# A change to a kernel

A Trainium2 kernel in Tile for eight cores. Each change is traced through the code before it is run; then its result is given, and at the end why.

## The inputs

From the reference program:

~~~python
kernel_name = 'mk_adj_seq_d2_adj_r2_edc3fb'
~~~

The reference program's inputs, by name, type and shape, before any split over the cores:

~~~text
x: bfloat16 [64, 128, 256]
adj: bfloat16 [64, 128, 128]
L0_gnn_Wq: bfloat16 [256, 256]
L0_gnn_bq: bfloat16 [256]
L0_gnn_Wk: bfloat16 [256, 256]
L0_gnn_bk: bfloat16 [256]
L0_gnn_Wv: bfloat16 [256, 256]
L0_gnn_bv: bfloat16 [256]
L0_gnn_Wo: bfloat16 [256, 256]
L0_gnn_bo: bfloat16 [256]
L0_gnn_g1: bfloat16 [256]
L0_gnn_b1: bfloat16 [256]
L0_gnn_g2: bfloat16 [256]
L0_gnn_b2: bfloat16 [256]
L0_gnn_Wf1: bfloat16 [256, 1024]
L0_gnn_bf1: bfloat16 [1024]
L0_gnn_Wf2: bfloat16 [1024, 256]
L0_gnn_bf2: bfloat16 [256]
L1_gnn_W1: bfloat16 [256, 256]
L1_gnn_a_src1: bfloat16 [8, 32]
L1_gnn_a_dst1: bfloat16 [8, 32]
L1_gnn_g1: bfloat16 [256]
L1_gnn_b1: bfloat16 [256]
L1_gnn_W2: bfloat16 [256, 256]
L1_gnn_a_src2: bfloat16 [1, 256]
L1_gnn_a_dst2: bfloat16 [1, 256]
L1_gnn_g2: bfloat16 [256]
L1_gnn_b2: bfloat16 [256]
~~~

## The kernel

This version passes the check below. Parts that the changes do not touch are left out, as marked.

~~~python
import math
import concourse.bass as bass
import concourse.tile as tile
from concourse import mybir
from concourse.libnrt import PhysicalAddress
from concourse.masks import make_identity
from concourse.replica_groups import get_dma_mask_from_physical, logical_to_physical_core_id
from concourse.kernels.custom_comms.operand import get_peer_info
BF = mybir.dt.bfloat16
F32 = mybir.dt.float32
AF = mybir.ActivationFunctionType
OP = mybir.AluOpType
AX = mybir.AxisListType
ET = mybir.EngineType
EIGHT = ("core_a", "core_b", "hbm")
G = 8
NP = 4
D = 256
H = 8
HD = 32
INV = 1.0 / math.sqrt(HD)
C0 = 0.0
C1 = 0.0
def input_shard_spec():
    return {"x": (EIGHT, None, None), "adj": (EIGHT, None, None)}
def kernel(tc, ins, outs):
# ... lines 27 to 29 left out
    with ExitStack() as ctx:
        ctx.enter_context(nc.allow_low_precision(reason="bf16 activations"))
        ctx.enter_context(nc.allow_non_contiguous_dma(reason="small"))
        cst = ctx.enter_context(tc.tile_pool(name="cst", bufs=1))
        wk = ctx.enter_context(tc.tile_pool(name="wk", bufs=2))
        w4 = ctx.enter_context(tc.tile_pool(name="w4", bufs=4))
        sm = ctx.enter_context(tc.tile_pool(name="sm", bufs=8))
        ps = ctx.enter_context(tc.tile_pool(name="ps", bufs=8, space=bass.MemoryType.PSUM))
        dr = ctx.enter_context(tc.tile_pool(name="dr", bufs=4, space=bass.MemoryType.DRAM))
        def mm():
            return ps.tile([128, 512], F32, name="mm")
        def mmb():
            return ps.tile([128, 1024], BF, name="mm")
        cur = {"load": None, "insts": []}
        NS = mybir.DependencyInfo(mybir.DependencyClass.NoSync, mybir.DependencyReason.DATA)
        def phase(table, after=()):
            ld = nc.scalar.preload_act_table_set(table)
            for i in cur["insts"] + list(after):
                tc.add_manual_dep(ld.ins, i.ins.name, NS, reason="table phase")
            cur["load"], cur["insts"] = ld, []
        def act(**kw):
            i = nc.scalar.activation(**kw)
            if kw["func"] in (AF.Exp, AF.Ln, AF.Gelu):
                tc.add_manual_dep(i.ins, cur["load"].ins.name, NS, reason="table phase")
                cur["insts"].append(i)
            return i
        EXPS, GELU = "natural_log_exp_and_others", "gelu_and_others"
        phase(EXPS)
        res = cst.tile([128, 2, NP * 512], BF, name="res")
        xs = cst.tile([128, G, D], BF, name="xs")
        adjs = cst.tile([128, G, 128], BF, name="adjs")
# ... lines 61 to 66 left out
        for i, ns in enumerate(vecs):
            t = cst.tile([32, 128], BF, name=f"prm{i}")
# ... lines 69 to 75 left out
        def vload(names):
            for n in names:
                i, r = divmod(row[n], 32)
                k = 8 if n == "L0_gnn_bf1" else 2
                nc.scalar.dma_start(out=prms[i][r:r + k, :], in_=ins[n].rearrange("(c p) -> c p", p=128))
        def wload(n, cols, kt=2):
            t = cst.tile([128, kt, cols], BF, name="w_" + n)
            nc.sync.dma_start(out=t[:], in_=ins[n].rearrange("(k p) n -> p k n", p=128))
            return t
# ... lines 85 to 92 left out
        rows = cst.tile([1, 6, 256], BF, name="rows")
# ... lines 94 to 98 left out
        w1x = cst.tile([128, 2, 264], BF, name="w1x")
        nc.sync.dma_start(out=w1x[:, :, 0:256], in_=ins["L1_gnn_W1"].rearrange("(k p) n -> p k n", p=128))
        w2x = cst.tile([128, 2, 257], BF, name="w2x")
        nc.sync.dma_start(out=w2x[:, :, 0:256], in_=ins["L1_gnn_W2"].rearrange("(k p) n -> p k n", p=128))
        nc.sync.dma_start(out=rows[:, 2, :], in_=ins["L1_gnn_a_src1"].rearrange("h k -> (h k)").unsqueeze(0))
        nc.sync.dma_start(out=rows[:, 3, :], in_=ins["L1_gnn_a_dst1"].rearrange("h k -> (h k)").unsqueeze(0))
        nc.sync.dma_start(out=rows[:, 4, :], in_=ins["L1_gnn_a_src2"][:])
        nc.sync.dma_start(out=rows[:, 5, :], in_=ins["L1_gnn_a_dst2"][:])
        ident = cst.tile([128, 128], BF, name="ident")
        make_identity(nc, ident[:])
        ones = cst.tile([128, 128], BF, name="ones")
        nc.gpsimd.memset(ones[:], 1.0)
        eps0 = cst.tile([128, 1], F32, name="eps0")
        nc.gpsimd.memset(eps0[:], 1e-5)
        eps1 = cst.tile([128, 1], F32, name="eps1")
        nc.gpsimd.memset(eps1[:], 1e-6)
        cm0 = cst.tile([128, 1], F32, name="cm0")
        nc.gpsimd.memset(cm0[:], C0 - 1.0)
        cm1 = cst.tile([128, 1], F32, name="cm1")
        nc.gpsimd.memset(cm1[:], C1)
        pc = cst.tile([128, 64], F32, name="pc")
        def col(n, c):
            return pc[:, row[n] + c:row[n] + c + 1]
        def ln_stats(src, n, eps, act=act):
            st = sm.tile([128, n, 6], F32, name="lnst")
            mv = sm.tile([128, n, 2], F32, name="lnmv")
            for i, a in enumerate(src):
                nc.vector.bn_stats(out=st[:, i, :], in_=a)
            for i in range(n):
                nc.vector.bn_aggr(out=mv[:, i, :], in_=st[:, i, :])
            rs = sm.tile([128, n], F32, name="lnrs")
            act(out=rs[:], in_=mv[:, :, 1], func=AF.Ln, bias=eps[:], scale=1.0)
            act(out=rs[:], in_=rs[:], func=AF.Exp, scale=-0.5)
            nm = sm.tile([128, n], F32, name="lnnm")
            nc.vector.scalar_tensor_tensor(out=nm[:], in0=mv[:, :, 0], scalar=-1.0, in1=rs[:], op0=OP.mult, op1=OP.mult)
            return rs, nm
        def ln_steps(src, n, eps):
            st = sm.tile([128, n, 6], F32, name="lnst")
            mv = sm.tile([128, n, 2], F32, name="lnmv")
            yield "V", 0.41 * n
            for i, a in enumerate(src):
                nc.vector.bn_stats(out=st[:, i, :], in_=a)
            for i in range(n):
                nc.vector.bn_aggr(out=mv[:, i, :], in_=st[:, i, :])
            yield "A", 0.45
            rs = sm.tile([128, n], F32, name="lnrs")
            act(out=rs[:], in_=mv[:, :, 1], func=AF.Ln, bias=eps[:], scale=1.0)
            act(out=rs[:], in_=rs[:], func=AF.Exp, scale=-0.5)
            yield "V", 0.08
            nm = sm.tile([128, n], F32, name="lnnm")
            nc.vector.scalar_tensor_tensor(out=nm[:], in0=mv[:, :, 0], scalar=-1.0, in1=rs[:], op0=OP.mult, op1=OP.mult)
            return rs, nm
        def ln_newton(src, n, eps):
            st = sm.tile([128, n, 6], F32, name="lnst")
            mv = sm.tile([128, n, 2], F32, name="lnmv")
            yield "V", 0.41 * n
            for i, a in enumerate(src):
                nc.vector.bn_stats(out=st[:, i, :], in_=a)
            for i in range(n):
                nc.vector.bn_aggr(out=mv[:, i, :], in_=st[:, i, :])
            h = sm.tile([128, n], F32, name="lnh")
            y = sm.tile([128, n], F32, name="lnrs")
            t = sm.tile([128, n], F32, name="lnt")
            nm = sm.tile([128, n], F32, name="lnnm")
            I32 = mybir.dt.int32
            yield "V", 0.07
            nc.vector.tensor_scalar(out=h[:], in0=mv[:, :, 1], scalar1=eps, scalar2=0.5, op0=OP.add, op1=OP.mult)
            yield "V", 0.07
            nc.vector.tensor_scalar(out=y[:].bitcast(I32), in0=h[:].bitcast(I32), scalar1=-0.5, scalar2=float(0x5F3759DF - (1 << 22)), op0=OP.mult, op1=OP.add)
            for _ in range(2):
                yield "V", 0.07
                nc.vector.tensor_tensor(out=t[:], in0=y[:], in1=y[:], op=OP.mult)
                yield "V", 0.07
                nc.vector.tensor_tensor(out=t[:], in0=t[:], in1=h[:], op=OP.mult)
                yield "V", 0.07
                nc.vector.scalar_tensor_tensor(out=y[:], in0=t[:], scalar=-1.5, in1=y[:], op0=OP.add, op1=OP.mult)
            yield "V", 0.08
            nc.vector.scalar_tensor_tensor(out=nm[:], in0=mv[:, :, 0], scalar=-1.0, in1=y[:], op0=OP.mult, op1=OP.mult)
            return y, nm
        def norm_steps(dst, src, rs, nm, n, e):
            for i in range(n):
                yield e, 0.26 if e == "V" else 0.53
                normalize(nc.vector if e == "V" else nc.gpsimd, dst[:, i, :], src(i), rs, nm, i)
        def tr_steps(dst, xn, n, gname, bname, engs):
            pt = []
            last = []
            for c in range(2):
                p_ = yield ("P", 0.11 * n) + (((last[0],),) if last else ())
                if not pt:
                    pt.append(mmb())
                v = pt[0][:].rearrange("p (c t) -> p c t", c=2)
                for i in range(n):
                    nc.tensor.transpose(v[:, c, i * 128:(i + 1) * 128], xn[:, i, c * 128:(c + 1) * 128], ident[:])
                last.append(p_)
            out = []
            for c in range(2):
                o_ = yield ("A" if engs[c] == "a" else "V", (0.32 if engs[c] == "v" else 0.45) if n == 2 else (0.45 if engs[c] == "v" else 0.6), (last[c],))
                affine(engs[c], dst[:, c, :], v[:, c, 0:n * 128], col(gname, c), col(bname, c))
                out.append(o_)
            return out
        def normalize(eng, dst, src, rs, nm, i):
            eng.tensor_scalar(out=dst, in0=src, scalar1=rs[:, i:i + 1], scalar2=nm[:, i:i + 1], op0=OP.mult, op1=OP.add)
        def transpose_affine(dst, xn, n, gname, bname, engs):
            pt = mmb()
            v = pt[:].rearrange("p (c t) -> p c t", c=2)
            for c in range(2):
                for i in range(n):
                    nc.tensor.transpose(v[:, c, i * 128:(i + 1) * 128], xn[:, i, c * 128:(c + 1) * 128], ident[:])
            for c in range(2):
                affine(engs[c], dst[:, c, :], v[:, c, 0:n * 128], col(gname, c), col(bname, c))
        def affine(e, dst, src, sc, bi):
            if e == "a":
                act(out=dst, in_=src, func=AF.Identity, bias=bi, scale=sc if sc is not None else 1.0)
            elif sc is None:
                nc.vector.tensor_scalar(out=dst, in0=src, scalar1=bi, scalar2=None, op0=OP.add)
            else:
                nc.vector.tensor_scalar(out=dst, in0=src, scalar1=sc, scalar2=bi, op0=OP.mult, op1=OP.add)
        def pcols(i):
            ptp = mmb()
            nc.tensor.transpose(ptp[:, 0:32], prms[i][:], ident[0:32, 0:32])
            nc.vector.tensor_copy(out=pc[:, 32 * i:32 * i + 32], in_=ptp[:, 0:32])
        pcols(0)
        qT = cst.tile([128, 2, 1024], BF, name="qT")
        kT = cst.tile([128, 2, 1024], BF, name="kT")
        V = cst.tile([128, G, H, 33], BF, name="V")
        nc.gpsimd.memset(V[:, :, :, 32:33], 1.0)
        m0 = cst.tile([128, G, 128], BF, name="m0")
        m1 = cst.tile([128, G, 128], BF, name="m1")
        bor = cst.tile([128, 256], BF, name="bor")
        bfr = cst.tile([128, 256], BF, name="bfr")
        def l0_proj(q):
            gs = range(4 * q, 4 * q + 4)
            rs, nm = yield from ln_steps([xs[:, g, :] for g in gs], 4, eps0)
            xn = wk.tile([128, 4, D], BF, name="xn")
            yield from norm_steps(xn, lambda i: xs[:, gs[i], :], rs, nm, 4, "V")
            nT = wk.tile([128, 2, 512], BF, name="nT")
# ... lines 235 to 253 left out
        def masks():
# ... lines 255 to 259 left out
            ew = w4.tile([128, 2, G, 128], BF, name="R")
# ... lines 261 to 269 left out
        def rowbias():
            bvB = cst.tile([128, 2, 128], BF, name="bvB")
# ... lines 272 to 284 left out
        def resid(p):
            yield "G", 1.1
            nc.gpsimd.tensor_tensor(out=xb[:, 2 * p:2 * p + 2], in0=xs[:, 2 * p:2 * p + 2], in1=bor[:].unsqueeze(1).to_broadcast([128, 2, D]), op=OP.add)
        rD = cst.tile([128, G, H], F32, name="rD")
        xb = xs
        hid = cst.tile([128, G, D], BF, name="hid")
        hb = hid
        attn = cst.tile([128, G, D], BF, name="attn")
        attT = cst.tile([128, 2, 1024], BF, name="attT")
        Es = {}
        def l0_sc(p):
            g0 = 2 * p
            E = w4.tile([128, 2, 2, 2, 2, 128], BF, name="R")
# ... lines 298 to 312 left out
        def l0_attn(p):
            g0 = 2 * p
            E = Es.pop(p)
# ... lines 316 to 335 left out
            for c in range(2):
                for j in range(2):
                    nc.tensor.transpose(v[:, c, j * 128:(j + 1) * 128], attn[:, g0 + j, c * 128:(c + 1) * 128], ident[:])
            yield ATTT, 0.33 if ATTT == "V" else 0.48
            if ATTT == "V":
                nc.vector.tensor_copy(out=attT[:, :, g0 * 128:(g0 + 2) * 128], in_=v[:, :, 0:256])
            else:
                act(out=attT[:, :, g0 * 128:(g0 + 2) * 128], in_=v[:, :, 0:256], func=AF.Copy)
            yield "P", 0.85
            o = mm()
# ... lines 346 to 348 left out
            yield "V", 0.6
            nc.vector.tensor_tensor(out=hid[:, g0:g0 + 2, :], in0=o[:].rearrange("p (g d) -> p g d", g=2), in1=xb[:, g0:g0 + 2, :], op=OP.add)
        h2T = cst.tile([128, 2, 1024], BF, name="h2T")
        def ffn_ln(p):
            g0 = 2 * p
            hs_ = [hid[:, g0 + j, :] for j in range(2)]
            rs, nm = yield from (ln_newton(hs_, 2, 1e-5) if p in NEWT2 else ln_steps(hs_, 2, eps0))
            xn = w4.tile([128, 2, D], BF, name="xn2")
            yield from norm_steps(xn, lambda j: hid[:, g0 + j, :], rs, nm, 2, NORM2[p])
            yield from tr_steps(h2T[:, :, g0 * 128:(g0 + 2) * 128], xn, 2, "L0_gnn_g2", "L0_gnn_b2", "va")
        def ffn_bias(p):
            g0 = 2 * p
            yield "G", 1.1
            nc.gpsimd.tensor_tensor(out=hb[:, g0:g0 + 2, :], in0=hid[:, g0:g0 + 2, :], in1=bfr[:].unsqueeze(1).to_broadcast([128, 2, D]), op=OP.add)
        gT = cst.tile([128, 8, 1024], BF, name="gT")
        def ffn_up(q):
            sl = slice(512 * q, 512 * q + 512)
            for c in range(8):
                p_ = yield "P", 0.75, ()
                u = mm()
                for k in range(2):
                    nc.tensor.matmul(u[:], lhsT=wf1[:, k, c * 128:(c + 1) * 128], rhs=h2T[:, k, sl], start=k == 0, stop=k == 1)
                yield "A", 0.58, (p_,)
                act(out=gT[:, c, sl], in_=u[:], func=AF.Gelu, bias=pc[:, row["bf1"] + c:row["bf1"] + c + 1])
        x3 = hid
        def ffn_down(p):
            g0 = 2 * p
            for j in range(2):
                for cc_ in range(0, 8, 4):
                    p_ = yield "P", 0.65, ()
                    if j == 0 and cc_ == 0:
                        o = mm()
                    for c in range(cc_, cc_ + 4):
                        nc.tensor.matmul(o[:, j * 256:(j + 1) * 256], lhsT=gT[:, c, (g0 + j) * 128:(g0 + j + 1) * 128], rhs=wf2[:, c, :], start=c == 0, stop=c == 7)
            yield "V", 0.6, (p_,)
            nc.vector.tensor_tensor(out=x3[:, g0:g0 + 2, :], in0=o[:].rearrange("p (g d) -> p g d", g=2), in1=hb[:, g0:g0 + 2, :], op=OP.add)
        ws2 = cst.tile([128, 2, 128], BF, name="ws2")
        wst = cst.tile([128, 2, 48], BF, name="wst")
        nc.gpsimd.memset(wst[:], 0.0)
        blk = cst.tile([48, 8, 128], BF, name="blk")
        sel = cst.tile([48, 8, 128], BF, name="sel")
# ... lines 390 to 392 left out
        abs_ = cst.tile([128, 4, 256], BF, name="abs")
        def l1_weights():
# ... lines 395 to 400 left out
            tmp = w4.tile([128, 4, 2, 256], BF, name="R")
            red = cst.tile([128, 2, 2, 8], F32, name="wred")
            red2 = cst.tile([128, 2, 2], F32, name="wred2")
# ... lines 404 to 413 left out
            yield "G", 0.5
            nc.gpsimd.tensor_copy(out=w1x[:, :, 256:264], in_=red[:, 1])
            for o in (0, 32):
                nc.gpsimd.tensor_copy(out=wst[:, :, o:o + 8], in_=red[:, 1])
                nc.gpsimd.tensor_copy(out=wst[:, :, o + 8:o + 16], in_=red[:, 0])
            yield "G", 0.5
            nc.gpsimd.tensor_copy(out=w2x[:, :, 256:257], in_=red2[:, 1].unsqueeze(2))
            for k in range(2):
                nc.gpsimd.tensor_copy(out=ws2[:, k, :], in_=red2[:, 0, k:k + 1].to_broadcast([128, 128]))
        H1 = cst.tile([128, G, H, 33], BF, name="H1")
        H2 = cst.tile([128, G, 257], BF, name="H2")
        x4 = attn
        snd = [cst.tile([128, 512], BF, name=f"snd{p}") for p in range(NP)]
        rts = {}
        nT3 = {}
        def l1_a0(p):
            g0 = 2 * p
            xs_ = [x3[:, g0 + j, :] for j in range(2)]
            rs, nm = yield from (ln_newton(xs_, 2, 1e-6) if p in NEWT3 else ln_steps(xs_, 2, eps1))
            xn = w4.tile([128, 2, D], BF, name="xn3")
            yield from norm_steps(xn, lambda j: x3[:, g0 + j, :], rs, nm, 2, NORM3[p])
            nT = w4.tile([128, 2, 256], BF, name="nT3")
            yield from tr_steps(nT, xn, 2, "L1_gnn_g1", "L1_gnn_b1", TR3)
            nT3[p] = nT
        def l1_a1(p):
            g0 = 2 * p
            nT = nT3[p]
            n_ = ()
            p_ = yield "P", 0.43, n_
            sr = mm()
            for k in range(2):
                nc.tensor.matmul(sr[0:48, 0:256], lhsT=wst[:, k, :], rhs=nT[:, k, :], start=k == 0, stop=k == 1)
            yield "A", 0.27, (p_,)
            rt = w4.tile([48, 256], BF, name="rt")
            act(out=rt[:], in_=sr[0:48, 0:256], func=AF.Copy)
            rts[p] = rt
            for j in range(2):
# ... lines 451 to 459 left out
        def l1_a2(p):
            g0 = 2 * p
            rt = rts[p]
            R = w4.tile([128, 2, 8, 128], BF, name="R")
# ... lines 464 to 483 left out
            for j in range(2):
# ... lines 485 to 491 left out
                rd = sm.tile([128, H], F32, name="rd1")
                nc.vector.reciprocal(out=rd[:], in_=ov[:, :, 32])
                yield "V", 0.34
                t = w4.tile([128, H, HD], BF, name="att1")
                nc.vector.tensor_tensor(out=t[:], in0=ov[:, :, 0:32], in1=rd[:].unsqueeze(2).to_broadcast([128, H, HD]), op=OP.mult)
                yield X4E, 0.63 if X4E == "G" else 0.2
                (nc.gpsimd if X4E == "G" else nc.vector).tensor_tensor(out=x4[:, g, :], in0=t[:].rearrange("p h d -> p (h d)"), in1=x3[:, g, :], op=OP.add)
        def l1_b(p):
            g0 = 2 * p
            rs, nm = yield from ln_steps([x4[:, g0 + j, :] for j in range(2)], 2, eps1)
            xn = w4.tile([128, 2, D], BF, name="xn4")
            yield from norm_steps(xn, lambda j: x4[:, g0 + j, :], rs, nm, 2, NORM4[p])
            nT = w4.tile([128, 2, 256], BF, name="nT4")
# ... lines 505 to 510 left out
            V2 = w4.tile([128, 2, 128], BF, name="V2")
            act(out=V2[:].rearrange("p g n -> p (g n)"), in_=vp[:, 0:256], func=AF.Exp, scale=-0.8)
            A2 = sm.tile([128, 2], F32, name="A2")
            C2 = sm.tile([128, 2], F32, name="C2")
            R = w4.tile([128, 2, 128], BF, name="R2")
# ... lines 516 to 532 left out
            for j in range(2):
# ... lines 534 to 538 left out
                rd = sm.tile([128, 1], F32, name="rd2")
# ... lines 540 to 544 left out
        viol = cst.tile([128, 4], BF, name="viol")
        cnt = cst.tile([128, 4], F32, name="cnt")
        nc.vector.memset(cnt[:], 0.0)
        def guard_weights():
            yield "G", 4.0
            av = adjs[:].rearrange("p g m -> p (g m)")
            far = w4.tile([128, G * 128], BF, name="R")
# ... lines 552 to 554 left out
            mx = cst.tile([128, 1], F32, name="gmx")
# ... lines 556 to 559 left out
            wc = cst.tile([128, 2, 18], BF, name="gwc")
# ... lines 561 to 563 left out
            sq = cst.tile([128, 2, 2, 18], BF, name="gsq")
# ... lines 565 to 573 left out
            bd = cst.tile([1, 3, 18], F32, name="gbd")
# ... lines 575 to 583 left out
        def guard():
            yield "V", 0.6
            dv = rD[:].rearrange("p g h -> p (g h)")
            t0 = cst.tile([128, 64], F32, name="gt0")
# ... lines 588 to 597 left out
            tot = cst.tile([1, 1], F32, name="gtot")
            nc.vector.tensor_reduce(out=tot[:], in_=p2[0:1, 0:4], axis=AX.X, op=OP.add)
            flg = cst.tile([1, 1], mybir.dt.int32, name="flg")
            nc.vector.tensor_scalar(out=flg[:], in0=tot[:], scalar1=0.5, scalar2=None, op0=OP.is_gt)
            gv.append(nc.values_load(flg[0:1, 0:1], min_val=0, max_val=1))
        def guarded():
            with tc.tile_pool(name="sl", bufs=1) as sl:
                with tc.If(gv[0] > 0, preferred_fallthrough_block=False):
                    with tc.For_i(0, G, 1) as g:
                        slow(sl, g)
        joined = cst.tile([128, 1], BF, name="joined")
        nc.gpsimd.memset(res[:, 1, 0:1], 0.0)
        def slow(sl, g):
            A = nc.scalar.activation
            t = bass.ds(g * 128, 128)
            def norm(src, eps, gn, bn):
                rs, nm = ln_stats([src], 1, eps, A)
                xn = sl.tile([128, 1, D], BF, name="s_xn")
                normalize(nc.vector, xn[:, 0, :], src, rs, nm, 0)
                nT = sl.tile([128, 2, 128], BF, name="s_nT")
                transpose_affine(nT, xn, 1, gn, bn, "vv")
                return nT
            def soft(l, a, wgt, out, rhs):
                mx = sm.tile([128, 1], F32, name="s_mx")
                nc.vector.tensor_reduce(out=mx[:], in_=l[:], axis=AX.X, op=OP.max)
                nc.vector.tensor_scalar(out=mx[:], in0=mx[:], scalar1=-1.0, scalar2=None, op0=OP.mult)
                e = sl.tile([128, 128], F32, name="s_e")
                A(out=e[:], in_=l[:], func=AF.Exp, bias=mx[:], scale=1.0)
                z = sm.tile([128, 2], F32, name="s_z")
                nc.vector.tensor_reduce(out=z[:, 0:1], in_=e[:], axis=AX.X, op=OP.add)
                if wgt is not None:
                    nc.vector.tensor_tensor(out=e[:], in0=e[:], in1=wgt, op=OP.mult)
                    nc.vector.tensor_reduce(out=z[:, 1:2], in_=e[:], axis=AX.X, op=OP.add)
                    nc.vector.tensor_scalar(out=z[:, 0:1], in0=z[:, 0:1], scalar1=1e-6, scalar2=None, op0=OP.mult)
                    nc.vector.tensor_tensor(out=z[:, 0:1], in0=z[:, 0:1], in1=z[:, 1:2], op=OP.max)
                nc.vector.reciprocal(out=z[:, 0:1], in_=z[:, 0:1])
                w = sl.tile([128, 128], BF, name="s_w")
                nc.vector.tensor_scalar(out=w[:], in0=e[:], scalar1=z[:, 0:1], scalar2=None, op0=OP.mult)
                pt = mmb()
                nc.tensor.transpose(pt[:, 0:128], w[:], ident[:])
                wT = sl.tile([128, 128], BF, name="s_wT")
                nc.vector.tensor_copy(out=wT[:], in_=pt[:, 0:128])
                n = rhs.shape[-1]
                o = mm()
                nc.tensor.matmul(o[:, 0:n], lhsT=wT[:], rhs=rhs, start=True, stop=True)
                nc.vector.tensor_copy(out=out, in_=o[:, 0:n])
            l = sl.tile([128, 128], F32, name="s_l")
            a2 = sl.tile([128, 128], F32, name="s_a2")
            aw = sl.tile([128, 128], F32, name="s_aw")
            ag_ = sl.tile([128, 128], BF, name="s_ag")
            nc.vector.tensor_copy(out=ag_[:].unsqueeze(1), in_=adjs[:, bass.ds(g, 1), :])
            ag = ag_[:]
            Vg = sl.tile([128, H, 33], BF, name="s_V")
            nc.vector.tensor_copy(out=Vg[:].unsqueeze(1), in_=V[:, bass.ds(g, 1), :, :])
            xg = sl.tile([128, D], BF, name="s_xg")
            nc.vector.tensor_copy(out=xg[:].unsqueeze(1), in_=xb[:, bass.ds(g, 1), :])
            qg = sl.tile([128, 2, 2, 128], BF, name="s_q")
            nc.vector.tensor_copy(out=qg[:, 0], in_=qT[:, :, t])
            nc.vector.tensor_copy(out=qg[:, 1], in_=kT[:, :, t])
            nc.vector.tensor_scalar(out=a2[:], in0=ag, scalar1=2.0, scalar2=-1.0, op0=OP.mult, op1=OP.add)
            nc.vector.tensor_scalar(out=aw[:], in0=ag, scalar1=0.75, scalar2=0.25, op0=OP.mult, op1=OP.add)
            at = sl.tile([128, D], BF, name="s_at")
            for h in range(H):
                rp, c = slice(32 * (h % 4), 32 * (h % 4) + 32), h // 4
                o = mm()
                nc.tensor.matmul(o[:, 0:128], lhsT=qg[rp, 0, c, :], rhs=qg[rp, 1, c, :], start=True, stop=True)
                nc.vector.scalar_tensor_tensor(out=l[:], in0=o[:, 0:128], scalar=INV, in1=a2[:], op0=OP.mult, op1=OP.add)
                soft(l, None, aw[:], at[:, h * 32:(h + 1) * 32], Vg[:, h, 0:32])
            pt = mmb()
            for c in range(2):
                nc.tensor.transpose(pt[:, c * 128:(c + 1) * 128], at[:, c * 128:(c + 1) * 128], ident[:])
            aT = sl.tile([128, 2, 128], BF, name="s_aT")
            nc.vector.tensor_copy(out=aT[:].rearrange("p c n -> p (c n)"), in_=pt[:, 0:256])
            o = mm()
            for k in range(2):
                nc.tensor.matmul(o[:, 0:256], lhsT=aT[:, k, :], rhs=wo[:, k, :], start=k == 0, stop=k == 1)
            hs = sl.tile([128, D], BF, name="s_h")
            nc.vector.tensor_tensor(out=hs[:], in0=o[:, 0:256], in1=xg[:], op=OP.add)
            nT = norm(hs[:], eps0, "L0_gnn_g2", "L0_gnn_b2")
            nc.vector.tensor_tensor(out=hs[:], in0=hs[:], in1=bfr[:], op=OP.add)
            gs = sl.tile([128, 8, 128], BF, name="s_g")
            for c in range(8):
                u = mm()
                for k in range(2):
                    nc.tensor.matmul(u[:, 0:128], lhsT=wf1[:, k, c * 128:(c + 1) * 128], rhs=nT[:, k, :], start=k == 0, stop=k == 1)
                A(out=gs[:, c, :], in_=u[:, 0:128], func=AF.Gelu, bias=pc[:, row["bf1"] + c:row["bf1"] + c + 1])
            o = mm()
            for c in range(8):
                nc.tensor.matmul(o[:, 0:256], lhsT=gs[:, c, :], rhs=wf2[:, c, :], start=c == 0, stop=c == 7)
            nc.vector.tensor_tensor(out=hs[:], in0=o[:, 0:256], in1=hs[:], op=OP.add)
            idf = sl.tile([128, 128], F32, name="s_id")
            nc.vector.tensor_copy(out=idf[:], in_=ident[:])
            def gat(w, src, gn, bn, nh, asrc, adst, dst):
                nT = norm(src, eps1, gn, bn)
                o = mm()
                for k in range(2):
                    nc.tensor.matmul(o[:, 0:256], lhsT=nT[:, k, :], rhs=w[:, k, 0:256], start=k == 0, stop=k == 1)
                hh = sl.tile([128, D], BF, name="s_hh")
                nc.vector.tensor_copy(out=hh[:], in_=o[:, 0:256])
                st = sl.tile([128, 2, nh], F32, name=f"s_st{nh}")
                tb = sl.tile([128, D], F32, name="s_tb")
                for i, av in enumerate((asrc, adst)):
                    nc.vector.tensor_tensor(out=tb[:], in0=o[:, 0:256], in1=av, op=OP.mult)
                    nc.vector.tensor_reduce(out=st[:, i, :], in_=tb[:].rearrange("p (h d) -> p h d", h=nh), axis=AX.X, op=OP.add)
                dd = D // nh
                for h in range(nh):
                    nc.vector.tensor_copy(out=l[:], in_=st[:, 1, h:h + 1].to_broadcast([128, 128]))
                    p = mm()
                    nc.tensor.matmul(p[:, 0:128], lhsT=l[:], rhs=idf[:], start=True, stop=True)
                    u = sl.tile([128, 128], F32, name="s_u")
                    nc.vector.tensor_scalar(out=u[:], in0=p[:, 0:128], scalar1=st[:, 0, h:h + 1], scalar2=None, op0=OP.add)
                    nc.vector.scalar_tensor_tensor(out=u[:], in0=u[:], scalar=0.2, in1=u[:], op0=OP.mult, op1=OP.max)
                    nc.vector.tensor_tensor(out=u[:], in0=u[:], in1=ag, op=OP.add)
                    soft(u, None, None, at[:, h * dd:(h + 1) * dd], hh[:, h * dd:(h + 1) * dd])
                nc.vector.tensor_tensor(out=dst, in0=at[:], in1=src, op=OP.add)
            x4s = sl.tile([128, D], BF, name="s_x4")
            gat(w1x, hs[:], "L1_gnn_g1", "L1_gnn_b1", H, abs_[:, 0, :], abs_[:, 1, :], x4s[:])
            gat(w2x, x4s[:], "L1_gnn_g2", "L1_gnn_b2", 1, abs_[:, 2, :], abs_[:, 3, :], res[:, 1, bass.ds(g * 256, 256)])
        def select(p):
            return nc.vector.tensor_copy(out=snd[p][:].unsqueeze(1), in_=res[:, bass.ds(gv[0], 1), p * 512:(p + 1) * 512])
        ATTT, X4E = "V", "G"
        NORM2, NORM3, NORM4 = "GGVV", "GGGG", "GGGG"
        TR3 = TR4 = "aa"
        NEWT2, NEWT3 = (2, 3), (0, 1)
        START = {"proj0": 2.9, "proj1": 5.0, "masks": 6.5, "rowbias": 7.0, "pcols1": 9.0, "w1": 13.5}
        def one(f, *a, eng="V", cost=0.0):
            def g():
                yield eng, cost
                f(*a)
            return g
        def merge(streams):
            free = {"P": 0.0, "A": 0.0, "V": 0.0, "G": 0.0}
            done, active, waiting = {}, [], list(streams)
            def advance(st):
                try:
                    d = st["g"].send(st["id"])
                except StopIteration:
                    return False
                st["next"] = d
                deps = [st["id"]] if len(d) == 2 else list(d[2])
                st["ready"] = max([st["t0"]] + [st["ops"][x] + (0.06 if st["eng"][x] == d[0] else 0.22) for x in deps if x is not None])
                return True
            def release():
                again = True
                while again:
                    again = False
                    for st in list(waiting):
                        if all(x in done for x in st[4]):
                            waiting.remove(st)
                            o = {"name": st[0], "prio": st[1], "g": st[2](*st[3]), "id": None, "ops": {}, "eng": {}, "n": 0,
                                 "t0": max([START.get(st[0], 0.0)] + [done[x] + 0.2 for x in st[4]])}
                            if advance(o):
                                active.append(o)
                            else:
                                done[o["name"]] = o["t0"]
                                again = True
            release()
            while active:
                def key(o):
                    e = o["next"][0]
                    st = max(o["ready"], free[e]) if e != "*" else max([o["ready"]] + list(free.values()))
                    return (round(st / TICK), o["prio"], st)
                o = min(active, key=key)
                e, c = o["next"][0], o["next"][1]
                if e == "*":
                    st = max([o["ready"]] + list(free.values()))
                    for x in free:
                        free[x] = st + c
                else:
                    st = max(o["ready"], free[e])
                    free[e] = st + c
                i = o["n"]
                o["n"] += 1
                o["ops"][i] = st + c
                o["eng"][i] = e
                o["id"] = i
                if not advance(o):
                    active.remove(o)
                    done[o["name"]] = max(o["ops"].values())
                    release()
            assert not waiting, [x[0] for x in waiting]
            return done
        TICK = 0.12
        def branch(table):
            guarded()
            phase(table, after=[nc.vector.tensor_copy(out=joined[:], in_=res[:, 1, 0:1])])
        S = []
        def add(name, prio, f, args=(), after=()):
            S.append((name, prio, f, args, list(after)))
        add("proj0", 0, l0_proj, (0,))
        add("proj1", 4, l0_proj, (1,))
        add("masks", 3, masks)
        add("rowbias", 5, rowbias)
        add("pcols1", 6, one(pcols, 1, eng="P", cost=0.1), (), ["proj1"])
        add("w1", 20, l1_weights, (), ["proj1"])
        add("gw", 21, guard_weights, (), ["w1", "pcols1"])
        for p in range(NP):
            q = p // 2
            add(f"res{p}", 8, resid, (p,), [f"proj{q}", "rowbias"])
            add(f"sc{p}", 5 + p, l0_sc, (p,), [f"proj{q}"] + ([f"attn{p - 3}"] if p == 3 else []))
            add(f"attn{p}", 5 + p, l0_attn, (p,), [f"sc{p}", "masks", f"res{p}"])
            add(f"ln{p}", 5 + p, ffn_ln, (p,), [f"attn{p}", "pcols1"])
            add(f"hb{p}", 15, ffn_bias, (p,), [f"ln{p}"])
            add(f"down{p}", 10 + p, ffn_down, (p,), [f"up{q}", f"hb{p}"] + ([f"down{p - 1}"] if p % 2 else []))
            add(f"a0{p}", 10 + p, l1_a0, (p,), [f"down{p}"] + ([] if p in NEWT3 else ["expsB"]))
            add(f"a1{p}", 10 + p, l1_a1, (p,), [f"a0{p}", "w1", "expsB"])
            add(f"a2{p}", 10 + p, l1_a2, (p,), [f"a1{p}", "expsB"])
            add(f"b{p}", 10 + p, l1_b, (p,), [f"a2{p}", "expsB"])
        add("geluA", 0, one(phase, GELU, eng="A", cost=1.3), (), ["sc0", "sc1", "sc2", "sc3", "ln0", "ln1"])
        add("up0", 1, ffn_up, (0,), ["geluA"])
        add("guard", 9, guard, (), ["attn0", "attn1", "attn2", "attn3", "gw"])
        add("up1", 2, ffn_up, (1,), ["geluA", "ln2", "ln3", "up0"])
        add("expsB", 0, one(branch, EXPS, eng="*", cost=1.5), (), ["up1", "guard", "down0", "down1"])
        with tc.manual_schedule(engines={ET.PE, ET.Activation, ET.DVE, ET.Pool}):
            merge(S)
        recv = cst.tile([128, NP, 8, 512], BF, name="recv")
        outv = out.rearrange("(r c g) p d -> c p r g d", r=8, c=NP)
        with tc.collective(replica_groups=[list(range(8))], shared_outs=[recv[:]], sems=NP) as cc:
            for k in range(NP):
                for arm in tc.SwitchCoreId([ET.Pool, ET.SP], n=128):
                    r = arm.logical % 8
                    dst = logical_to_physical_core_id(arm.logical - r)
                    if r == 0:
                        if k == 0:
                            cc.wait_entry_barrier(synchronizes=[recv[:]])
                        cnt = sum(bin(get_dma_mask_from_physical(logical_to_physical_core_id(arm.logical + q), dst)).count("1") for q in range(1, 8))
                        nc.sync.dma_start(out=outv[k, :, 0], in_=snd[k][:].rearrange("p (g d) -> p g d", g=2))
                        cc.wait_inc(cc.sems[k], cnt, acquire=[recv[:, k]])
                        for q in range(1, 8):
                            nc.sync.dma_start(out=outv[k, :, q], in_=recv[:, k, q, :].rearrange("p (g d) -> p g d", g=2))
                    else:
                        info = get_peer_info(arm.pa, PhysicalAddress.from_phys(dst, node_id=arm.pa.node_id))
                        cc.remote_dma(recv[:, k, r, :], snd[k][:], remote_sem=cc.sems[k], pid=info.peer_pid, routing_id=info.peer_routing_id, dma_engine_mask=info.peer_dma_mask)
~~~

## The check

Each version is built for the chip and then run in the instruction-level simulator with its race detector on. The run must end, and the outputs must be finite and agree with the reference within bounds. A version can fail by a data race, a semaphore race, a deadlock, NaN or inf, wrong values, a read of memory that it has not written, or a refusal by the build. The simulator fills memory that was never written with NaN and refuses most reads of bytes that still belong to an earlier tile. Tile gives a tile its slot at its first write; tiles of one tag take their slots in the order in which the code first writes them, while other ready work may be reordered; a deadlock over slots is found when the kernel is built.

## Change 1, to the kernel above

~~~diff
--- before.py
+++ after.py
@@ -116,6 +116,8 @@
         nc.gpsimd.memset(cm0[:], C0 - 1.0)
         cm1 = cst.tile([128, 1], F32, name="cm1")
         nc.gpsimd.memset(cm1[:], C1)
+        mhalf = cst.tile([128, 4], F32, name="mhalf")
+        nc.gpsimd.memset(mhalf[:], -0.5)
         pc = cst.tile([128, 64], F32, name="pc")
         def col(n, c):
             return pc[:, row[n] + c:row[n] + c + 1]
@@ -148,7 +150,7 @@
             nm = sm.tile([128, n], F32, name="lnnm")
             nc.vector.scalar_tensor_tensor(out=nm[:], in0=mv[:, :, 0], scalar=-1.0, in1=rs[:], op0=OP.mult, op1=OP.mult)
             return rs, nm
-        def ln_newton(src, n, eps):
+        def ln_pow(src, n, eps):
             st = sm.tile([128, n, 6], F32, name="lnst")
             mv = sm.tile([128, n, 2], F32, name="lnmv")
             yield "V", 0.41 * n
@@ -158,20 +160,11 @@
                 nc.vector.bn_aggr(out=mv[:, i, :], in_=st[:, i, :])
             h = sm.tile([128, n], F32, name="lnh")
             y = sm.tile([128, n], F32, name="lnrs")
-            t = sm.tile([128, n], F32, name="lnt")
             nm = sm.tile([128, n], F32, name="lnnm")
-            I32 = mybir.dt.int32
-            yield "V", 0.07
-            nc.vector.tensor_scalar(out=h[:], in0=mv[:, :, 1], scalar1=eps, scalar2=0.5, op0=OP.add, op1=OP.mult)
-            yield "V", 0.07
-            nc.vector.tensor_scalar(out=y[:].bitcast(I32), in0=h[:].bitcast(I32), scalar1=-0.5, scalar2=float(0x5F3759DF - (1 << 22)), op0=OP.mult, op1=OP.add)
-            for _ in range(2):
-                yield "V", 0.07
-                nc.vector.tensor_tensor(out=t[:], in0=y[:], in1=y[:], op=OP.mult)
-                yield "V", 0.07
-                nc.vector.tensor_tensor(out=t[:], in0=t[:], in1=h[:], op=OP.mult)
-                yield "V", 0.07
-                nc.vector.scalar_tensor_tensor(out=y[:], in0=t[:], scalar=-1.5, in1=y[:], op0=OP.add, op1=OP.mult)
+            yield "G", 0.1
+            nc.gpsimd.tensor_scalar(out=h[:], in0=mv[:, :, 1], scalar1=eps, scalar2=None, op0=OP.add)
+            yield "G", 0.1
+            nc.gpsimd.tensor_tensor(out=y[:], in0=h[:], in1=mhalf[:, 0:n], op=OP.pow)
             yield "V", 0.08
             nc.vector.scalar_tensor_tensor(out=nm[:], in0=mv[:, :, 0], scalar=-1.0, in1=y[:], op0=OP.mult, op1=OP.mult)
             return y, nm
@@ -352,7 +345,7 @@
         def ffn_ln(p):
             g0 = 2 * p
             hs_ = [hid[:, g0 + j, :] for j in range(2)]
-            rs, nm = yield from (ln_newton(hs_, 2, 1e-5) if p in NEWT2 else ln_steps(hs_, 2, eps0))
+            rs, nm = yield from (ln_pow(hs_, 2, 1e-5) if p in NEWT2 else ln_steps(hs_, 2, eps0))
             xn = w4.tile([128, 2, D], BF, name="xn2")
             yield from norm_steps(xn, lambda j: hid[:, g0 + j, :], rs, nm, 2, NORM2[p])
             yield from tr_steps(h2T[:, :, g0 * 128:(g0 + 2) * 128], xn, 2, "L0_gnn_g2", "L0_gnn_b2", "va")
@@ -429,7 +422,7 @@
         def l1_a0(p):
             g0 = 2 * p
             xs_ = [x3[:, g0 + j, :] for j in range(2)]
-            rs, nm = yield from (ln_newton(xs_, 2, 1e-6) if p in NEWT3 else ln_steps(xs_, 2, eps1))
+            rs, nm = yield from (ln_pow(xs_, 2, 1e-6) if p in NEWT3 else ln_steps(xs_, 2, eps1))
             xn = w4.tile([128, 2, D], BF, name="xn3")
             yield from norm_steps(xn, lambda j: x3[:, g0 + j, :], rs, nm, 2, NORM3[p])
             nT = w4.tile([128, 2, 256], BF, name="nT3")
@@ -609,53 +602,56 @@
         nc.gpsimd.memset(res[:, 1, 0:1], 0.0)
         def slow(sl, g):
             A = nc.scalar.activation
+            P = nc.gpsimd
+            def acopy(out, in_):
+                A(out=out, in_=in_, func=AF.Copy)
             t = bass.ds(g * 128, 128)
             def norm(src, eps, gn, bn):
                 rs, nm = ln_stats([src], 1, eps, A)
                 xn = sl.tile([128, 1, D], BF, name="s_xn")
-                normalize(nc.vector, xn[:, 0, :], src, rs, nm, 0)
+                normalize(P, xn[:, 0, :], src, rs, nm, 0)
                 nT = sl.tile([128, 2, 128], BF, name="s_nT")
-                transpose_affine(nT, xn, 1, gn, bn, "vv")
+                transpose_affine(nT, xn, 1, gn, bn, "aa")
                 return nT
             def soft(l, a, wgt, out, rhs):
                 mx = sm.tile([128, 1], F32, name="s_mx")
                 nc.vector.tensor_reduce(out=mx[:], in_=l[:], axis=AX.X, op=OP.max)
-                nc.vector.tensor_scalar(out=mx[:], in0=mx[:], scalar1=-1.0, scalar2=None, op0=OP.mult)
+                P.tensor_scalar(out=mx[:], in0=mx[:], scalar1=-1.0, scalar2=None, op0=OP.mult)
                 e = sl.tile([128, 128], F32, name="s_e")
                 A(out=e[:], in_=l[:], func=AF.Exp, bias=mx[:], scale=1.0)
                 z = sm.tile([128, 2], F32, name="s_z")
                 nc.vector.tensor_reduce(out=z[:, 0:1], in_=e[:], axis=AX.X, op=OP.add)
                 if wgt is not None:
-                    nc.vector.tensor_tensor(out=e[:], in0=e[:], in1=wgt, op=OP.mult)
+                    P.tensor_tensor(out=e[:], in0=e[:], in1=wgt, op=OP.mult)
                     nc.vector.tensor_reduce(out=z[:, 1:2], in_=e[:], axis=AX.X, op=OP.add)
-                    nc.vector.tensor_scalar(out=z[:, 0:1], in0=z[:, 0:1], scalar1=1e-6, scalar2=None, op0=OP.mult)
+                    P.tensor_scalar(out=z[:, 0:1], in0=z[:, 0:1], scalar1=1e-6, scalar2=None, op0=OP.mult)
                     nc.vector.tensor_tensor(out=z[:, 0:1], in0=z[:, 0:1], in1=z[:, 1:2], op=OP.max)
                 nc.vector.reciprocal(out=z[:, 0:1], in_=z[:, 0:1])
                 w = sl.tile([128, 128], BF, name="s_w")
-                nc.vector.tensor_scalar(out=w[:], in0=e[:], scalar1=z[:, 0:1], scalar2=None, op0=OP.mult)
+                P.tensor_scalar(out=w[:], in0=e[:], scalar1=z[:, 0:1], scalar2=None, op0=OP.mult)
                 pt = mmb()
                 nc.tensor.transpose(pt[:, 0:128], w[:], ident[:])
                 wT = sl.tile([128, 128], BF, name="s_wT")
-                nc.vector.tensor_copy(out=wT[:], in_=pt[:, 0:128])
+                acopy(wT[:], pt[:, 0:128])
                 n = rhs.shape[-1]
                 o = mm()
                 nc.tensor.matmul(o[:, 0:n], lhsT=wT[:], rhs=rhs, start=True, stop=True)
-                nc.vector.tensor_copy(out=out, in_=o[:, 0:n])
+                acopy(out, o[:, 0:n])
             l = sl.tile([128, 128], F32, name="s_l")
             a2 = sl.tile([128, 128], F32, name="s_a2")
             aw = sl.tile([128, 128], F32, name="s_aw")
             ag_ = sl.tile([128, 128], BF, name="s_ag")
-            nc.vector.tensor_copy(out=ag_[:].unsqueeze(1), in_=adjs[:, bass.ds(g, 1), :])
+            P.tensor_copy(out=ag_[:].unsqueeze(1), in_=adjs[:, bass.ds(g, 1), :])
             ag = ag_[:]
             Vg = sl.tile([128, H, 33], BF, name="s_V")
-            nc.vector.tensor_copy(out=Vg[:].unsqueeze(1), in_=V[:, bass.ds(g, 1), :, :])
+            P.tensor_copy(out=Vg[:].unsqueeze(1), in_=V[:, bass.ds(g, 1), :, :])
             xg = sl.tile([128, D], BF, name="s_xg")
-            nc.vector.tensor_copy(out=xg[:].unsqueeze(1), in_=xb[:, bass.ds(g, 1), :])
+            P.tensor_copy(out=xg[:].unsqueeze(1), in_=xb[:, bass.ds(g, 1), :])
             qg = sl.tile([128, 2, 2, 128], BF, name="s_q")
-            nc.vector.tensor_copy(out=qg[:, 0], in_=qT[:, :, t])
-            nc.vector.tensor_copy(out=qg[:, 1], in_=kT[:, :, t])
-            nc.vector.tensor_scalar(out=a2[:], in0=ag, scalar1=2.0, scalar2=-1.0, op0=OP.mult, op1=OP.add)
-            nc.vector.tensor_scalar(out=aw[:], in0=ag, scalar1=0.75, scalar2=0.25, op0=OP.mult, op1=OP.add)
+            P.tensor_copy(out=qg[:, 0], in_=qT[:, :, t])
+            P.tensor_copy(out=qg[:, 1], in_=kT[:, :, t])
+            P.tensor_scalar(out=a2[:], in0=ag, scalar1=2.0, scalar2=-1.0, op0=OP.mult, op1=OP.add)
+            P.tensor_scalar(out=aw[:], in0=ag, scalar1=0.75, scalar2=0.25, op0=OP.mult, op1=OP.add)
             at = sl.tile([128, D], BF, name="s_at")
             for h in range(H):
                 rp, c = slice(32 * (h % 4), 32 * (h % 4) + 32), h // 4
@@ -667,14 +663,14 @@
             for c in range(2):
                 nc.tensor.transpose(pt[:, c * 128:(c + 1) * 128], at[:, c * 128:(c + 1) * 128], ident[:])
             aT = sl.tile([128, 2, 128], BF, name="s_aT")
-            nc.vector.tensor_copy(out=aT[:].rearrange("p c n -> p (c n)"), in_=pt[:, 0:256])
+            acopy(aT[:].rearrange("p c n -> p (c n)"), pt[:, 0:256])
             o = mm()
             for k in range(2):
                 nc.tensor.matmul(o[:, 0:256], lhsT=aT[:, k, :], rhs=wo[:, k, :], start=k == 0, stop=k == 1)
             hs = sl.tile([128, D], BF, name="s_h")
             nc.vector.tensor_tensor(out=hs[:], in0=o[:, 0:256], in1=xg[:], op=OP.add)
             nT = norm(hs[:], eps0, "L0_gnn_g2", "L0_gnn_b2")
-            nc.vector.tensor_tensor(out=hs[:], in0=hs[:], in1=bfr[:], op=OP.add)
+            P.tensor_tensor(out=hs[:], in0=hs[:], in1=bfr[:], op=OP.add)
             gs = sl.tile([128, 8, 128], BF, name="s_g")
             for c in range(8):
                 u = mm()
@@ -686,14 +682,14 @@
                 nc.tensor.matmul(o[:, 0:256], lhsT=gs[:, c, :], rhs=wf2[:, c, :], start=c == 0, stop=c == 7)
             nc.vector.tensor_tensor(out=hs[:], in0=o[:, 0:256], in1=hs[:], op=OP.add)
             idf = sl.tile([128, 128], F32, name="s_id")
-            nc.vector.tensor_copy(out=idf[:], in_=ident[:])
+            P.tensor_copy(out=idf[:], in_=ident[:])
             def gat(w, src, gn, bn, nh, asrc, adst, dst):
                 nT = norm(src, eps1, gn, bn)
                 o = mm()
                 for k in range(2):
                     nc.tensor.matmul(o[:, 0:256], lhsT=nT[:, k, :], rhs=w[:, k, 0:256], start=k == 0, stop=k == 1)
                 hh = sl.tile([128, D], BF, name="s_hh")
-                nc.vector.tensor_copy(out=hh[:], in_=o[:, 0:256])
+                acopy(hh[:], o[:, 0:256])
                 st = sl.tile([128, 2, nh], F32, name=f"s_st{nh}")
                 tb = sl.tile([128, D], F32, name="s_tb")
                 for i, av in enumerate((asrc, adst)):
@@ -701,15 +697,15 @@
                     nc.vector.tensor_reduce(out=st[:, i, :], in_=tb[:].rearrange("p (h d) -> p h d", h=nh), axis=AX.X, op=OP.add)
                 dd = D // nh
                 for h in range(nh):
-                    nc.vector.tensor_copy(out=l[:], in_=st[:, 1, h:h + 1].to_broadcast([128, 128]))
+                    P.tensor_copy(out=l[:], in_=st[:, 1, h:h + 1].to_broadcast([128, 128]))
                     p = mm()
                     nc.tensor.matmul(p[:, 0:128], lhsT=l[:], rhs=idf[:], start=True, stop=True)
                     u = sl.tile([128, 128], F32, name="s_u")
-                    nc.vector.tensor_scalar(out=u[:], in0=p[:, 0:128], scalar1=st[:, 0, h:h + 1], scalar2=None, op0=OP.add)
+                    A(out=u[:], in_=p[:, 0:128], func=AF.Identity, bias=st[:, 0, h:h + 1], scale=1.0)
                     nc.vector.scalar_tensor_tensor(out=u[:], in0=u[:], scalar=0.2, in1=u[:], op0=OP.mult, op1=OP.max)
-                    nc.vector.tensor_tensor(out=u[:], in0=u[:], in1=ag, op=OP.add)
+                    P.tensor_tensor(out=u[:], in0=u[:], in1=ag, op=OP.add)
                     soft(u, None, None, at[:, h * dd:(h + 1) * dd], hh[:, h * dd:(h + 1) * dd])
-                nc.vector.tensor_tensor(out=dst, in0=at[:], in1=src, op=OP.add)
+                P.tensor_tensor(out=dst, in0=at[:], in1=src, op=OP.add)
             x4s = sl.tile([128, D], BF, name="s_x4")
             gat(w1x, hs[:], "L1_gnn_g1", "L1_gnn_b1", H, abs_[:, 0, :], abs_[:, 1, :], x4s[:])
             gat(w2x, x4s[:], "L1_gnn_g2", "L1_gnn_b2", 1, abs_[:, 2, :], abs_[:, 3, :], res[:, 1, bass.ds(g * 256, 256)])
@@ -755,14 +751,13 @@
             while active:
                 def key(o):
                     e = o["next"][0]
-                    st = max(o["ready"], free[e]) if e != "*" else max([o["ready"]] + list(free.values()))
+                    st = max(o["ready"], free[e if e != "*" else "A"])
                     return (round(st / TICK), o["prio"], st)
                 o = min(active, key=key)
                 e, c = o["next"][0], o["next"][1]
                 if e == "*":
-                    st = max([o["ready"]] + list(free.values()))
-                    for x in free:
-                        free[x] = st + c
+                    st = max(o["ready"], free["A"])
+                    free["A"] = st + c
                 else:
                     st = max(o["ready"], free[e])
                     free[e] = st + c
@@ -798,7 +793,7 @@
             add(f"attn{p}", 5 + p, l0_attn, (p,), [f"sc{p}", "masks", f"res{p}"])
             add(f"ln{p}", 5 + p, ffn_ln, (p,), [f"attn{p}", "pcols1"])
             add(f"hb{p}", 15, ffn_bias, (p,), [f"ln{p}"])
-            add(f"down{p}", 10 + p, ffn_down, (p,), [f"up{q}", f"hb{p}"] + ([f"down{p - 1}"] if p % 2 else []))
+            add(f"down{p}", 10 + p, ffn_down, (p,), [f"up{q}", f"hb{p}"] + (["expsB"] if q else []) + ([f"down{p - 1}"] if p % 2 else []))
             add(f"a0{p}", 10 + p, l1_a0, (p,), [f"down{p}"] + ([] if p in NEWT3 else ["expsB"]))
             add(f"a1{p}", 10 + p, l1_a1, (p,), [f"a0{p}", "w1", "expsB"])
             add(f"a2{p}", 10 + p, l1_a2, (p,), [f"a1{p}", "expsB"])
@@ -807,7 +802,7 @@
         add("up0", 1, ffn_up, (0,), ["geluA"])
         add("guard", 9, guard, (), ["attn0", "attn1", "attn2", "attn3", "gw"])
         add("up1", 2, ffn_up, (1,), ["geluA", "ln2", "ln3", "up0"])
-        add("expsB", 0, one(branch, EXPS, eng="*", cost=1.5), (), ["up1", "guard", "down0", "down1"])
+        add("expsB", 0, one(branch, EXPS, eng="*", cost=1.5), (), ["up1", "guard", "down0", "down1", "a00", "a01"])
         with tc.manual_schedule(engines={ET.PE, ET.Activation, ET.DVE, ET.Pool}):
             merge(S)
         recv = cst.tile([128, NP, 8, 512], BF, name="recv")
~~~

### Trace

1. The diff, hunk by hunk.
- `mhalf`: a `cst` tile [128, 4] F32, filled with -0.5 by a Pool memset.
- `ln_newton` becomes `ln_pow`: tag `lnt` goes; `h` (`lnh`) and `y` (`lnrs`) are now written by Pool, `y` through `OP.pow`.
- `ffn_ln` and `l1_a0`: callers renamed.
- `slow`: `P = nc.gpsimd` and `acopy`; many DVE operations move to Pool or ScalarE; `transpose_affine(..., "aa")`.
- `merge`: a `"*"` operation now occupies only clock `"A"`.
- `down2` and `down3` gain a dependency on `expsB`; `expsB` gains `a00` and `a01`.

2. Who fills `mhalf`? `nc.gpsimd.memset(mhalf[:], -0.5)` writes all 4 columns at set-up. The reader is `mhalf[:, 0:n]`. Both `ln_pow` calls pass n = 2, so the read is [128, 2], matching `h[:]` and `y[:]`. Writer and reader are both Pool instructions. The Trainium skill's GPSIMD page warns that consecutive Pool instructions are no barrier between Q7 cores; here each core reads its own 16 partitions, and Tile emits the semaphores for tile accesses. Closed.

3. Is the value of `y` the same? The old code had h = 0.5(var+eps), a bit-trick seed, and two steps y ← (y·y·h − 1.5)·y. Each step flips the sign, so two steps give +1/sqrt(var+eps). The new code has h = var+eps and y = h^(-0.5). The halving is gone, as it should be with `pow`. The base is at least about 1e-6, so no NaN from a negative or zero base. The sign and scale feed `nm = -mean*y` unchanged. Values agree.

4. Are the two Pool operands legal? `mv[:, :, 1]` is SBUF F32 with a step of 2 elements; `h`, `y` and `mhalf` are SBUF F32. Nothing is in PSUM. Whether the Pool `tensor_tensor` accepts `pow` is a separate question: the Trainium skill does not say. No printed line refuses it, so it remains a residual risk of a build refusal, not a finding.

5. Does any other name of the removed code survive? `t` and `I32` were local to `ln_newton`, and the two call sites are both renamed. `NEWT2` = (2, 3) and `NEWT3` = (0, 1) are kept. No dangling name is printed.

6. Slots of `lnh` and `lnrs` (8 each). `lnh` is written by ln2, ln3, a00, a01: four tiles, no reuse. `lnrs` is written by proj0, proj1, ln0 to ln3, a00, a01: eight, then `ln_stats` inside the branch reuses the oldest. proj0 precedes res0, attn0, ln0 and so on, and its normalizing reads are emitted long before `expsB`. No cycle. SBUF grows by one padded [128, 4] tile, and the eight `lnt` slots go; growth is not positive.

7. In `slow`, does Pool touch PSUM? One at a time: `normalize(P, xn, src...)` has `src` = `hs[:]` or `x4s[:]`, both `sl` tiles; `mx`, `e`, `z`, `w` are SBUF; `wgt` is `aw[:]`; `adjs`, `V`, `xb`, `qT`, `kT` are SBUF; `hs += bfr` SBUF; `idf` from `ident` SBUF; `l` from a broadcast of `st` SBUF; `u += ag` SBUF; `dst` is `x4s[:]` or `res[:, 1, ...]`, SBUF. The operations that read `o[:, ...]` or `p[:, 0:128]` in PSUM are either still `nc.vector` (the `l`, `hs`, `tb` operations) or became `acopy` or `A(... Identity ...)` on ScalarE, which may read PSUM. The bf16 transposes `pt` read by ScalarE start on element alignment. Closed by `acopy(wT[:], pt[:, 0:128])` and its like.

8. Shapes in `slow`. `A(out=u[:], in_=p[:, 0:128], func=AF.Identity, bias=st[:, 0, h:h + 1], scale=1.0)` is p + st, the same as the old add; the bias is [128, 1] F32. First trip h = 0 uses column 0, middle h = 4 column 4, last h = 7 column 7 of `st` [128, 2, 8]; for nh = 1 only column 0. `acopy(out, o[:, 0:n])`: n = 32 for the attention heads and for `gat` with nh = 8 (dd = 32), n = 256 for nh = 1; `at[:, 0:256]` holds it. `affine("a", ...)` calls `act` with Identity, which is not in `(AF.Exp, AF.Ln, AF.Gelu)`, so nothing is appended to `cur["insts"]` from within the loop.

9. Does the last write of `res` lose its order with `joined` and `select`? Before, DVE wrote it and DVE read it. Now Pool writes `res[:, 1, bass.ds(g * 256, 256)]` and DVE reads `res[:, 1, 0:1]` and the dynamic half in `select`. That is a cross-engine read-after-write on a tracked tile; Tile generates those semaphores, and the `If` is scheduled as a unit. g = 0, 4, 7 write columns 0, 1024 and 1792..2047, inside NP*512 = 2048.

10. `merge` with `"*"`. `key` uses `free[e if e != "*" else "A"]`; the taken branch sets `free["A"]`. `st["eng"]` stores `"*"` and is only compared. The clocks decide emission order; data order comes from dependencies.

11. Cycle among streams? `expsB` needs up1, guard, down0, down1, a00, a01. a00 needs down0 only, as 0 is in `NEWT3`; likewise a01. down0 has q = 0, so no `expsB` is added. up1 needs geluA, ln2, ln3, up0, none of which needs `expsB`. down2 needs up1, hb2, expsB; down3 also down2. a02 and a03 need those. Acyclic, so `assert not waiting` holds.

12. What is open when the branch is emitted? All res, sc, attn, ln, guard, gw, w1 streams are finished through `guard` and `up1`; a1, a2, b, down2, down3 wait on `expsB`. Only hb2 and hb3 can remain, and `ffn_bias` holds no PSUM tile. So no `mm` slot of 8 is held across the loop. That closes the suspicion that `"*"` no longer stopping every clock leaves a PSUM tile open around `slow`. nT3[0] and nT3[1] cross it, in a `w4` tag with 4 slots and 4 tiles, not used in `slow`.

13. Table phases: `phase(table, ...)` runs after up1's Gelus are emitted, and Exp and Ln users (a02, a03, a1, a2, b) wait on `expsB`. a00 and a01 use `pow` and Identity only, so they may run under the Gelu table.

14. PSUM after `expsB`: each stream printed (`down`, `tr_steps`) holds one tile and emits its reader before its next tile. l1_a1, l1_a2 and l1_b are partly left out, so their live tiles are not counted; the diff does not alter them. Tag `R`: tmp and far belong to w1 and gw, which precede `expsB`; the four a2 tiles come after all E tiles are read. Before ln2 the order of emission is unaffected by `ln_pow`, and ln2 needs attn2, so E2 is consumed by then.

15. Weighing. No fault was found. The riskiest new access is the PSUM-occupied branch window together with Pool's write of `res`; it is closed by the `expsB` dependency list and Tile's tracking. What remains is acceptance of `pow` on Pool by the builder, and slot order in left-out lines. The forecast is a pass, with a build refusal next, then a slot deadlock.

Verdict before the run: it passes the check (chance of passing: 77 in 100).

### Result

The version passed the check.

## Why change 1 passed

A near version deadlocked:

~~~text
concourse.bass_interp.DeadlockException: Deadlock detected!
Tile mm_965 (needed by I-937, BassTileConditionalBlock from kernel.py::598) is waiting for a slot of tag 'mm' (without tag= or offset=, a tile's tag is its name) of pool 'ps' (bufs=8); only 1 of that tag's slots is held (by mm_910), but this control-flow block can't start until as many are free as its body uses.
If the tiles on a line above must be live at the same time, raise bufs= for their tag or give some of them another tag.
Core 0, ins I-1505, BassTilePoolBoundary (release boundary of pool sl) from kernel.py::597 deadlocked waiting for instruction I-1048, InstTensorReduce from kernel.py::626 to complete in instruction I-1505
[cut]
~~~

From that version to this one:

~~~diff
--- before.py
+++ after.py
@@ -752,12 +752,11 @@
                 def key(o):
                     e = o["next"][0]
-                    st = max(o["ready"], free[e]) if e != "*" else max([o["ready"]] + list(free.values()))
+                    st = max(o["ready"], free[e if e != "*" else "A"])
                     return (round(st / TICK), o["prio"], st)
                 o = min(active, key=key)
                 e, c = o["next"][0], o["next"][1]
                 if e == "*":
-                    st = max([o["ready"]] + list(free.values()))
-                    for x in free:
-                        free[x] = st + c
+                    st = max(o["ready"], free["A"])
+                    free["A"] = st + c
                 else:
                     st = max(o["ready"], free[e])
@@ -795,5 +794,5 @@
             add(f"ln{p}", 5 + p, ffn_ln, (p,), [f"attn{p}", "pcols1"])
             add(f"hb{p}", 15, ffn_bias, (p,), [f"ln{p}"])
-            add(f"down{p}", 10 + p, ffn_down, (p,), [f"up{q}", f"hb{p}"] + ([f"down{p - 1}"] if p % 2 else []))
+            add(f"down{p}", 10 + p, ffn_down, (p,), [f"up{q}", f"hb{p}"] + (["expsB"] if q else []) + ([f"down{p - 1}"] if p % 2 else []))
             add(f"a0{p}", 10 + p, l1_a0, (p,), [f"down{p}"] + ([] if p in NEWT3 else ["expsB"]))
             add(f"a1{p}", 10 + p, l1_a1, (p,), [f"a0{p}", "w1", "expsB"])
@@ -804,5 +803,5 @@
         add("guard", 9, guard, (), ["attn0", "attn1", "attn2", "attn3", "gw"])
         add("up1", 2, ffn_up, (1,), ["geluA", "ln2", "ln3", "up0"])
-        add("expsB", 0, one(branch, EXPS, eng="*", cost=1.5), (), ["up1", "guard", "down0", "down1"])
+        add("expsB", 0, one(branch, EXPS, eng="*", cost=1.5), (), ["up1", "guard", "down0", "down1", "a00", "a01"])
         with tc.manual_schedule(engines={ET.PE, ET.Activation, ET.DVE, ET.Pool}):
             merge(S)
~~~

The place where it could most easily break is the emission point of `branch`. `guarded()` puts a `tc.If` block into a manually ordered stream, and its body takes many `mm` tiles through `slow`. The near version's message states the deciding rule: the block "can't start until as many are free as its body uses". A single `mm` tile still held is therefore fatal if its last reader is emitted behind the block. There `mm_910` was held, `mm_965` could not get its slot, and the block never started.

The message does not name the stream that held `mm_910`. Likely it was `ffn_down` for p = 2 or 3, whose `o` stays open over four "P" bursts until the final add, or `tr_steps` in a00 or a01, whose `pt` stays open until `affine`. In that version both could straddle `expsB`, which waited only for up1, guard, down0 and down1. Making `"*"` wait for every clock reserved modelled time, but it closed no open tile.

Here `(["expsB"] if q else [])` keeps down2 and down3 behind the block, and `"a00", "a01"` in the list of `expsB` makes those two finish first. a1, a2, b, a02 and a03 already wait for `expsB`. Only hb2 and hb3 can still be unfinished, and `ffn_bias` takes no PSUM tile. The clock edit alone was not run.

The trace in hindsight. Steps 11 and 12 decided it: the dependency lists are acyclic, and no stream with an `mm` tile can be open when the block is emitted. Recounted: eight `lnrs` tiles before the branch, four `nT3` tiles in four slots, and `res` columns up to 2047 of 2048 all hold. Step 14 rested partly on left-out lines (`l1_a1`, `l1_a2`, `l1_b`), and its claim that the order before ln2 is unaffected by `ln_pow` was not traced through the clocks. The pass settles the doubt in step 4, that the build accepts `OP.pow` on Pool, and the slot order in the left-out streams. It settles nothing about timing or behaviour on a chip.

To carry over. When a control-flow block is merged into a hand-ordered stream, list every stream that can be part-way through at that point and, for each tag whose tiles in the block's body are all first written there (here `mm`), check that the tiles held leave free as many of its slots as the body uses, or all of them if it uses more. Dependencies can guarantee this, where a modelled clock does not.
